# A change to a kernel

A Trainium2 kernel in raw Bass. Each change is traced through the code before it is run; then its result is given, and at the end why.

## The inputs

The reference program's inputs, by name, type and shape:

~~~text
L0_attn_x: float32 [8, 512, 128]
L0_attn_W_qkv: float32 [128, 384]
L0_ffn_gate_weight: float32 [32, 128]
L0_ffn_e_score_correction_bias: float32 [32]
L0_ffn_experts_gate_up: float32 [32, 128, 128]
L0_ffn_experts_down: float32 [32, 128, 64]
L0_ffn_shared_gate_w: float32 [128, 128]
L0_ffn_shared_up_w: float32 [128, 128]
L0_ffn_shared_down_w: float32 [128, 128]
L1_attn_q_w: float32 [128, 128]
L1_attn_q_b: float32 [128]
L1_attn_k_w: float32 [128, 128]
L1_attn_k_b: float32 [128]
L1_attn_v_w: float32 [128, 128]
L1_attn_v_b: float32 [128]
L1_attn_o_w: float32 [128, 128]
L1_attn_o_b: float32 [128]
L1_attn_qn_scale: float32 [128]
L1_attn_kn_scale: float32 [128]
L1_ffn_w_gate: int32 [384, 128]
L1_ffn_w_up: int32 [384, 128]
L1_ffn_w_down: int32 [128, 384]
~~~

## The kernel

This version passes the check below. Parts that the changes do not touch are left out, as marked.

~~~python
import math
from contextlib import ExitStack
import concourse.bass as bass
from concourse import mybir
F32 = mybir.dt.float32
F32R = mybir.dt.float32r
BF16 = mybir.dt.bfloat16
U32 = mybir.dt.uint32
I32 = mybir.dt.int32
ALU = mybir.AluOpType
ACT = mybir.ActivationFunctionType
AX = mybir.AxisListType
P = 128
NB = 8
T = 512
NT = T // P
H = 16
HD = P // H
HG = 4
NG = H // HG
CT = P // HG
PER_O = 2
NO = NG // PER_O
SLOT = CT // PER_O
PARTS = 3
PAIRS = 6
# ... lines 27 to 32 stand in the diff
NE = NG * NT
E = 32
EI = 64
NPAIR = E // 2
FF = NPAIR + 1
TOPG, TOPK, NGRP = 4, 6, 8
ROUTE_SCALE = 2.5
# ... lines 40 to 44 left out
WEIGHT_SCALE = 1.0 / 127.0
S1_N = H * NT
FB = 3
LATE = 8
HH = H // 2
V_AT, Q_AT, K_AT = 16, 24, 34
MT_AT = (48, 11)
OT_AT = (46, 9)
STATS_AT, NORM_AT = 16, 21
# ... lines 54 to 64 stand in the diff
TURNS = [t for n in range(S1_N) for t in [g for g, at in GUEST_AT.items() if at == n] + [n]]
BANK = {t: i % FB for i, t in enumerate(TURNS)}
def exists(turn, b):
    if not isinstance(b, int):
        return True
    if isinstance(turn, int):
        first, last = (1, NB) if turn < LATE else (0, NB - 1)
# ... lines 72 to 77 left out
def turn_before(turn, b):
    order = TURNS[:TURNS.index(turn)]
    for back in range(2):
# ... lines 81 to 83 left out
        order = TURNS
# ... lines 85 to 94 left out
def layernorm_buffers(ctx, nc, name):
    def sb(n, shape):
        return ctx.enter_context(nc.sbuf_tensor(f"{name}_{n}", shape, F32))
    def sem(n):
        return ctx.enter_context(nc.semaphore(f"{name}_{n}"))
# ... lines 100 to 109 left out
def layernorm_apply(nc, dve, g, ln, b, y):
    X = g["X"]
    dve.wait_ge(ln["pool"], 2 * b + 2)
    for k in range(NT):
        ins = nc.vector.tensor_scalar(X[:, b, k, :], y[:, k, :], ln["mv"][:, k, 0:1], ln["rstd"][:, k:k + 1],
                                      ALU.subtract, ALU.mult)
    ins.then_inc(ln["x_done"], 1)
def layernorm_apply_pool(nc, pool, g, ln, b, y, first=False):
# ... lines 118 to 122 left out
    nc.gpsimd.tensor_tensor(g["X"][:, b, :, :], y[:, :, :], ln["rstd"][:, :].unsqueeze(2).broadcast_to(spread),
                            ALU.mult).then_inc(ln["x_done"], 1)
# ... lines 125 to 139 left out
def divide_outputs(nc, att, n, o, rec, done):
    to, spread = outputs_of(att, n), [P, NT, HG, HD]
    for q in range(PER_O):
        ins = nc.vector.tensor_tensor(to[:, :, :, q, :], o[:, :, :, q, 0:HD],
# ... lines 144 to 149 left out
def write_pairs(sp, scratch, parts, n, done):
    dst = scratch.rearrange("r p t -> p r t")
    for k in range(2):
        src = parts[:, n, 0:2, :] if n == 0 else parts[:, n, 1 + k:2 + k, :].broadcast_to([P, 2, T])
        sp.dma_start(dst[:, 2 * k:2 * k + 2, :], src).then_inc(done, 16)
    sp.dma_start(dst[:, 4:6, :], parts[:, n, 0:3:2, :]).then_inc(done, 16)
def read_pairs(sp, scratch, dst, grp, done):
    for i in range(2):
        src = bass.AP(tensor=scratch.tensor, offset=(i * HH + 2 * grp) * T, ap=[[H * T, QKR], [1, 2 * T]])
        sp.dma_start(dst[HALF * i:HALF * i + QKR, 2 * grp:2 * grp + 2, :], src).then_inc(done, 16)
def split_in_parts(eng, ops, src, rest, parts, k, split, parts_done, zero=None):
# ... lines 161 to 183 left out
def attention0(outer, nc, g, x_t, w_qkv, load_more, more_in, e, m, wide):
    X, ident = g["X"], g["ident"]
    scratch = [[nc.dram_tensor(f"parts_{n}{i}", [PAIRS, P, T], BF16).ap() for i in range(2)] for n in "qk"]
    with ExitStack() as ctx:
        def sb(name, shape, dt=F32):
            return ctx.enter_context(nc.sbuf_tensor("a0_" + name, shape, dt))
        def sem(name):
            return outer.enter_context(nc.semaphore("a0_" + name))
# ... lines 192 to 200 left out
        qk, rest = (at_top(name, [P, 2, T], 2 * size + v_size * 4 + i * 2 * T * 4) for i, name in enumerate(("qk", "rest")))
        parts = e["parts0"]
        prob = sb("prob", [P, PSLOTS, UN, T])
        osb = [sb("osb0", [P, T]), e["dsb"]]
# ... lines 205 to 209 left out
        rec, att, ln = e["rec"], e["y"], e["ln0"]
        ps_s = ctx.enter_context(nc.psum_tensor("a0_ps_s", [P, 2, UN, T], F32))
        ps_f = ctx.enter_context(nc.psum_tensor("a0_ps_f", [P, FB, T], F32))
# ... lines 213 to 217 left out
        split, parts_done = sem("split"), sem("parts_done")
# ... lines 219 to 226 left out
        PARTS_C, OUT_C, MAX_C, MP_C = 2, 6 * 16, 2 * 16, 2
# ... lines 228 to 234 left out
        def _(sp):
# ... lines 236 to 241 left out
            def stack(b, p, grp, before=False):
                if before:
                    sp.wait_ge(s2_done, NU * (b - 2) + (grp + 1) * (NU // NG) + S2_C)
                for n, dst in ((0, qs), (1, ks)):
                    read_pairs(sp, scratch[n][p], dst[p], grp, stack_in[grp])
# ... lines 247 to 359 left out
                nc.tensor.matmul(ps_f[:, BANK["qk"[n]], :], w[:, n, :], xt[p][:, :], start=True,
                                 stop=True).then_inc((q_done, k_done)[n], 1)
# ... lines 362 to 524 left out
        def _(pool):
# ... lines 526 to 528 left out
            def split_max(b, half_no):
                k = 2 * b + half_no
                src = nmax[:, half_no, :, :]
# ... lines 532 to 636 left out
                nc.vector.tensor_copy(m["xh"][:, b, :], self.ps_x).then_inc(m["x_hi"], 1)
                dve.wait_ge(m["x_hi"], b + 1)
                nc.vector.tensor_tensor(m["xl"][:, b, :], self.ps_x, m["xh"][:, b, :],
                                        ALU.subtract).then_inc(m["x_free"], 1)
# ... lines 641 to 653 left out
            nc.gpsimd.tensor_tensor(m["xh"][:, b, :], xt, self.g["zero"][:, :].broadcast_to([P, T]),
                                    ALU.add).then_inc(m["x_split"], 1)
            pool.wait_ge(m["x_split"], 2 * i + 1)
            nc.gpsimd.tensor_tensor(m["xl"][:, b, :], xt, m["xh"][:, b, :], ALU.subtract).then_inc(m["x_split"], 1)
# ... lines 658 to 670 left out
class FirstOutput:
    def __init__(self, nc, g, e, m, osb, rec, att, ln, ot_done, rec_done, att_done, sum_done):
        self.nc, self.g, self.e, self.m, self.osb, self.rec, self.att, self.ln = nc, g, e, m, osb, rec, att, ln
# ... lines 674 to 681 left out
    def tensor(self, pe, ps, j):
        nc, m = self.nc, self.m
        if j == 5:
            pe.wait_ge(self.ln["x_done"], NB)
            pe.wait_ge(self.att_done, NO * NB + 1)
# ... lines 687 to 693 left out
                mm = nc.tensor.matmul(ps[:, k * E:(k + 1) * E], self.e["xt0"][:, k * P:(k + 1) * P], m["gate"][:, :],
                                      start=True, stop=True)
# ... lines 696 to 704 left out
    def vector(self, dve, ps, j):
        nc, e, m, rec, att = self.nc, self.e, self.m, self.rec, self.att
        last = NO * NB - 1
        if j == 0:
# ... lines 709 to 711 left out
            nc.vector.reciprocal(rec[:, :, :, :], o[:, :, :, :, HD]).then_inc(self.rec_done, 1)
# ... lines 713 to 717 left out
        if j == 6:
            dve.wait_ge(m["x_turned"], NB)
            nc.vector.tensor_copy(e["xt0"][:, :], ps).then_inc(m["x_copied"], 1)
            nc.vector.tensor_copy(m["xh"][:, NB - 1, :], ps).then_inc(m["x_hi"], 1)
        if j == 7:
            dve.wait_ge(m["x_hi"], NB - len(X_POOL))
            nc.vector.tensor_tensor(m["xl"][:, NB - 1, :], ps, m["xh"][:, NB - 1, :],
                                    ALU.subtract).then_inc(m["x_free"], 1)
    def gpsimd(self, pool, j):
        if j == 1:
            pool.wait_ge(self.att_done, NO * NB + 1)
            self.nc.gpsimd.tensor_tensor(self.att[:, :, :], self.att[:, :, :], self.X, ALU.add).then_inc(self.sum_done, 1)
        if j == 3:
            layernorm_pool(self.nc, pool, self.g, self.ln, NB - 1)
            layernorm_apply_pool(self.nc, pool, self.g, self.ln, NB - 1, self.att, first=True)
def attention1_early(ctx, nc, first, wide):
    def sem(name):
        return ctx.enter_context(nc.semaphore("a1_" + name))
# ... lines 736 to 748 stand in the diff
    e["dsb"] = ctx.enter_context(nc.sbuf_tensor("moe_dsb", [P, T], F32))
    e["rec"] = ctx.enter_context(nc.sbuf_tensor("a0_rec", [P, NT, HG, PER_O], F32))
    e["ln0"] = layernorm_buffers(ctx, nc, "a0")
    e["y"] = ctx.enter_context(nc.sbuf_tensor("moe_y", [P, NT, P], F32))
    e["ln"] = layernorm_buffers(ctx, nc, "moe")
    e["scratch"] = [[nc.dram_tensor(f"parts1_{n}{i}", [PAIRS, P, T], BF16).ap() for i in range(2)] for n in "qk"]
    for name in ("w_scaled", "x_step", "x_pow", "xr_done", "xrh_done", "f_done", "f_taken", "rope_done", "split",
                 "parts_done", "parts_out"):
        e[name] = sem(name)
# ... lines 758 to 766 stand in the diff
        self.ct_taken = ct_taken
    def tensor(self, pe, k):
        nc, g, e = self.nc, self.g, self.e
        f_done, f_taken, dst = e["f_done"], e["f_taken"], self.ps_t
        if k == HEAD_TURN:
            pe.wait_ge(self.t_taken, self.t_free)
            pe.wait_ge(e["xr_done"], 1)
# ... lines 774 to 781 stand in the diff
            pe.wait_ge(f_taken, i + 1)
            nc.tensor.matmul(dst, e["wh"][:, i, :], e["xrh"][:, :], start=True, stop=False)
# ... lines 784 to 790 stand in the diff
    def scalar(self, act, k):
        nc, e = self.nc, self.e
        if k == HEAD_TURN + 1:
# ... lines 794 to 807 stand in the diff
        nc, e, c = self.nc, self.e, self.c
        turned = e["turned"]
# ... lines 810 to 835 stand in the diff
    def vector(self, dve, k):
        nc, e, x0 = self.nc, self.e, self.g["X"][:, 0, :, :]
        x_step = e["x_step"]
        if k == HEAD_RMS:
            nc.vector.tensor_tensor(e["xr"][:, :, :], x0, x0, ALU.mult).then_inc(x_step, 2)
        if k == HEAD_RMS + 1:
            dve.wait_ge(x_step, 2)
            nc.vector.tensor_reduce(e["ms"][:, :], e["xr"][:, :, :], AX.X, ALU.add).then_inc(x_step, 1)
            dve.wait_ge(x_step, 3)
            nc.vector.tensor_scalar(e["ms"][:, :], e["ms"][:, :], 1.0 / P, RMS_EPS, ALU.mult,
                                    ALU.add).then_inc(x_step, 1)
        if k == HEAD_SCALE:
            dve.wait_ge(e["x_pow"], 1)
            nc.vector.tensor_tensor(e["xr"][:, :, :], x0, e["rr"][:, :].unsqueeze(2).broadcast_to([P, NT, P]),
                                    ALU.mult).then_inc(e["xr_done"], 1)
    def weights(self, dve, j):
        nc, e, c = self.nc, self.e, self.c
# ... lines 853 to 866 stand in the diff
        if k == HEAD_POW:
            pool.wait_ge(e["x_step"], 4)
            nc.gpsimd.tensor_tensor(e["rr"][:, :], e["ms"][:, :], self.g["neg_half"][:, :],
                                    ALU.pow).then_inc(e["x_pow"], 1)
    def sync(self, sp):
        e = self.e
        parts_to_dram(sp, e, 0, 0)
        load_stacks(sp, e, (e["qs0"], e["ks0"]), 0, 0)
def parts_to_dram(sp, e, b, p):
    for n in range(2):
        sp.wait_ge(e["parts_done"], 2 * b + n + 1 + PARTS_C)
        write_pairs(sp, e["scratch"][n][p], e["parts"], n, e["parts_out"])
def load_stacks(sp, e, dsts, b, p):
    sp.wait_ge(e["parts_out"], OUT_C * (b + 1) + OUT_C)
# ... lines 881 to 883 left out
def attention1(ctx, nc, g, c, e, xh, xl, ff):
    X, ident = g["X"], g["ident"]
    with ExitStack() as inner:
        def sb(name, shape, dt=F32):
            return ctx.enter_context(nc.sbuf_tensor("a1_" + name, shape, dt))
        def sem(name):
            return ctx.enter_context(nc.semaphore("a1_" + name))
        w, bqk, norm_scale, vb, ob, cos, sin = (c[n] for n in ATT1_SHAPES)
        xb, xr, ms, rr, xrh, xrl, wh, wl, turned, qk, rest, parts = (
            e[n] for n in ("xb", "xr", "ms", "rr", "xrh", "xrl", "wh", "wl", "turned", "qk", "rest", "parts"))
        xn = xb
        att_t = sb("att_t", [P, T])
        xt = [e["xt0"], sb("xt1", [P, T])]
# ... lines 897 to 900 left out
        osb = sb("osb", [P, 2, T])
        rec = sb("rec", [P, NT, HG, PER_O])
        att = sb("att", [P, NT, P])
        ln = layernorm_buffers(ctx, nc, "a1")
        ps_s = inner.enter_context(nc.psum_tensor("a1_ps_s", [P, 2, UN, T], F32))
        ps_f = inner.enter_context(nc.psum_tensor("a1_ps_f", [P, 2, T], F32))
        ps_o = inner.enter_context(nc.psum_tensor("a1_ps_o", [P, T], F32))
        ps_t = inner.enter_context(nc.psum_tensor("a1_ps_t", [P, NT, P], F32))
        x_step, x_pow, xr_done, xrh_done, f_done, f_taken, rope_done, split, parts_done, parts_out, stack_in = (
# ... lines 910 to 921 left out
        def _(sp):
# ... lines 923 to 928 left out
            for src, ints, _, _ in ff["weights"]:
                sp.dma_start(ints[:, :, :], src).then_inc(ff["in"], 16)
# ... lines 931 to 936 left out
        def _(act):
            def take(dst, src, ready, value, done):
                act.wait_ge(ready, value)
                nc.scalar.activation(dst, src, ACT.Copy).then_inc(done, 1)
            def take_o(b, n):
                act.wait_ge(ot_done, NO * b + n - 1 + OT_C)
                take(osb[:, n, :], ps_o[:, :], pv_done, NE * b + PER_O * NT * (n + 1) + PV_C, o_taken)
            def units(b, p, u0, u1, qk_on, front, back, tail):
                for u in range(u0, u1):
                    if back:
# ... lines 947 to 949 left out
                        nc.scalar.activation(prob[:, u % PSLOTS, :, :], ps_s[:, u % 2, :, :], ACT.Sigmoid,
                                             scale=float(HD) ** -0.5).then_inc(exp_done, 1)
                    if u % 16 == 1 and (back if u > 16 else tail):
                        take_o(*((b, u // 16 - 1) if u > 16 else (b - 1, NO - 1)))
# ... lines 954 to 956 left out
            take_o(NB - 1, NO - 1)
            nc.scalar.activation(e["table"][:, :], g["zero"][:, :], ACT.Silu)
        @block.tensor
        def _(pe):
            pe.sem_inc(s2_done, S2_C)
            pe.sem_inc(pv_done, PV_C)
            pe.sem_inc(ot_done, OT_C)
            def v_product(b, p):
# ... lines 965 to 971 stand in the diff
                    pe.wait_ge(x_step, 4 * b + 1)
                elif k == 1:
                    pe.wait_ge(xr_done, b + 1)
                    if v_too:
                        pe.wait_ge(v_taken, b)
                if k >= 2:
                    pe.wait_ge(f_taken, FN * b + max(k - 1, 2))
                if k < 2:
                    src = (xb, xr)[k]
                    for kt in range(NT):
                        mm = nc.tensor.transpose(ps_f[:, k, kt * P:(kt + 1) * P], src[:, kt, :], g["ident"][:, :])
                else:
                    dst = ps_f[:, k % 2, :]
                    nc.tensor.matmul(dst, wh[:, k - 2, :], xrh[:, :], start=True, stop=False)
                    nc.tensor.matmul(dst, wl[:, k - 2, :], xrh[:, :], start=False, stop=False)
                    mm = nc.tensor.matmul(dst, wh[:, k - 2, :], xrl[:, :], start=False, stop=True)
                mm.then_inc(f_done, 1)
            def s2(b, p, u):
                grp, kt, pair = u // (2 * NT), u // 2 % NT, u % 2
# ... lines 991 to 998 left out
            def pv(b, p, e):
                grp, kt = e // NT, e % NT
                if e == 0:
                    pe.wait_ge(v_taken, b + 1)
                if e % (PER_O * NT) == 0:
                    pe.wait_ge(o_taken, NO * b + grp // PER_O + O_C)
# ... lines 1005 to 1010 left out
            def turn_o(b, n):
                pe.wait_ge(o_taken, NO * b + n + 1 + O_C)
                if n == 0:
                    pe.wait_ge(x_parted, b + XP_C)
                else:
                    pe.wait_ge(att_done, NO * b + n + ATT_C)
                for qt in range(NT):
                    mm = nc.tensor.transpose(ps_t[:, qt, :], osb[:, n, qt * P:(qt + 1) * P], ident[:, :])
                mm.then_inc(ot_done, 1)
            def turn_all(b):
                pe.wait_ge(att_done, NO * (b + 1) + ATT_C)
                for kt in range(NT):
                    mm = nc.tensor.transpose(ps_t[:, kt, :], att[:, kt, :], ident[:, :])
                mm.then_inc(at_done, 1)
# ... lines 1025 to 1031 stand in the diff
                pe.wait_ge(xn_done, b + 1)
                pe.wait_ge(y_taken, b + 1 + Y_C)
                for kt in range(NT):
                    mm = nc.tensor.transpose(ps_t[:, kt, :], xn[:, kt, :], ident[:, :])
                mm.then_inc(x_turned, 1)
            def units(b, p, u0, u1, qk_on, front, back, tail):
                for u in range(u0, u1):
                    if front and u == (V_FIRST_AT if is_first(b) else V1_AT):
# ... lines 1040 to 1061 left out
        def _(dve):
# ... lines 1063 to 1065 left out
            def rms(b):
# ... lines 1067 to 1071 left out
                nc.vector.tensor_tensor(xr[:, :, :], xb[:, :, :], xb[:, :, :], ALU.mult).then_inc(x_step, 1)
                dve.wait_ge(x_step, c + 2)
                nc.vector.tensor_reduce(ms[:, :], xr[:, :, :], AX.X, ALU.add).then_inc(x_step, 1)
                dve.wait_ge(x_step, c + 3)
                nc.vector.tensor_scalar(ms[:, :], ms[:, :], 1.0 / P, RMS_EPS, ALU.mult, ALU.add).then_inc(x_step, 1)
            def scale_x(b):
                dve.wait_ge(x_pow, b + 1)
                nc.vector.tensor_tensor(xr[:, :, :], xb[:, :, :],
                                        rr[:, :].unsqueeze(2).broadcast_to([P, NT, P]), ALU.mult).then_inc(xr_done, 1)
            def take_front(b, p, k):
                dve.wait_ge(f_done, FN * b + k + 1)
                if k == 0:
                    nc.vector.tensor_copy(xt[p][:, :], ps_f[:, k, :]).then_inc(f_taken, 1)
                    return
                if k == 1:
                    nc.vector.tensor_copy(xrh[:, :], ps_f[:, k, :]).then_inc(xrh_done, 1)
# ... lines 1088 to 1103 stand in the diff
                if isinstance(b, int) and b < 2:
                    dve.wait_ge(cleared, 2 * b + 2)
                dve.wait_ge(v_done, b + 1)
                nc.vector.tensor_tensor(v_tiles(va[p])[:, :, :, 0:HD],
                                        ps_f[:, 1, :].rearrange("p (k h d) -> p k h d", k=NT, h=H),
                                        vb[:, :].rearrange("p (h d) -> p h d", h=H).unsqueeze(1).broadcast_to(
                                            [P, NT, H, HD]), ALU.add).then_inc(v_taken, 1)
            def divide(b, n):
                o = output_parts(ps_t[:, :, :].rearrange("p k d -> p (k d)"))
                dve.wait_ge(ot_done, NO * b + n + 1 + OT_C)
                nc.vector.tensor_scalar_add(rec[:, :, :, :], o[:, :, :, :, HD], RENORM_EPS).then_inc(rec_done, 1)
                dve.wait_ge(rec_done, 2 * (NO * b + n) + 1)
                nc.vector.reciprocal(rec[:, :, :, :], rec[:, :, :, :]).then_inc(rec_done, 1)
                dve.wait_ge(rec_done, 2 * (NO * b + n) + 2)
                divide_outputs(nc, att, n, o, rec, att_done)
            def take_all(b):
                dve.wait_ge(at_done, b + 1)
                nc.vector.tensor_copy(att_t[:, :], ps_t[:, :, :]).then_inc(at_taken, 1)
            def add_x(b):
                dve.wait_ge(y_done, b + 1)
                nc.vector.tensor_tensor(att[:, :, :], ps_t[:, :, :],
                                        ob[:, :].unsqueeze(1).broadcast_to([P, NT, P]), ALU.add).then_inc(y_taken, 1)
                dve.wait_ge(y_taken, b + 1 + Y_C)
                nc.vector.tensor_tensor(att[:, :, :], att[:, :, :], X[:, b, :, :], ALU.add).then_inc(sum_done, 1)
# ... lines 1128 to 1134 left out
            def part_x(b):
                src = ps_t[:, :, :].rearrange("p k d -> p (k d)")
                dve.wait_ge(x_turned, b + 1)
                nc.vector.memset(ln["gate"][:, :], 0.0)
                nc.vector.tensor_copy(xh[:, b, :], src).then_inc(x_hi, 1)
                dve.wait_ge(x_hi, b + 1)
                nc.vector.tensor_tensor(xl[:, b, :], src, xh[:, b, :], ALU.subtract).then_inc(x_parted, 1)
            def units(b, p, u0, u1, qk_on, front, back, tail):
                for u in range(u0, u1):
# ... lines 1144 to 1153 left out
                    if back and is_last(b) and u in FFN_W_AT:
                        if u == FFN_W_AT[0]:
                            dve.wait_ge(ff["in"], 16 * len(ff["weights"]))
                            dve.wait_ge(rope_done, 2 * NB + R_C)
# ... lines 1158 to 1177 left out
        def _(pool):
            for i in range(2):
                nc.gpsimd.memset(v_tiles(va[i])[:, :, :, HD + 1:CT], 0.0)
                nc.gpsimd.memset(va[i][:, 0:SLOT], 0.0).then_inc(cleared, 1)
                nc.gpsimd.memset(v_tiles(va[i])[:, :, :, HD:HD + 1], 1.0).then_inc(cleared, 1)
# ... lines 1183 to 1185 left out
            def split_qk(b, n):
                pool.wait_ge(parts_out, OUT_C * b + OUT_C)
                pool.wait_ge(rope_done, 2 * b + n + 1 + R_C)
                split_in_parts(pool, nc.gpsimd, qk[:, n, :], rest[:, :], parts[:, n, :, :], 2 * b + n, split,
                               parts_done, g["zero"][:, :].broadcast_to([P, T]))
# ... lines 1191 to 1194 left out
                    power(b + 2)
                    split_qk(b + 2, 0)
                    split_qk(b + 2, 1)
            layernorm_pool(nc, pool, g, e["ln"], NB - 1)
            power(1)
            layernorm_apply_pool(nc, pool, g, e["ln"], NB - 1, e["y"])
# ... lines 1201 to 1207 stand in the diff
                 y_done, y_taken, sum_done, x_turned, x_hi, x_parted):
        self.nc, self.g, self.w, self.ob, self.osb, self.rec, self.att, self.att_t, self.ln = (
            nc, g, w, ob, osb, rec, att, att_t, ln)
        self.xh, self.xl, self.ot_done, self.rec_done, self.att_done, self.at_done, self.at_taken = (
            xh, xl, ot_done, rec_done, att_done, at_done, at_taken)
        self.y_done, self.y_taken, self.sum_done, self.x_turned, self.x_hi, self.x_parted = (
            y_done, y_taken, sum_done, x_turned, x_hi, x_parted)
        self.X = g["X"][:, NB - 1, :, :]
    def tensor(self, pe, ps, k):
        nc, ident = self.nc, self.g["ident"]
        tiles = ps.rearrange("p (k d) -> p k d", k=NT)
        if k == 0:
            for qt in range(NT):
                mm = nc.tensor.transpose(tiles[:, qt, :], self.osb[:, qt * P:(qt + 1) * P], ident[:, :])
            mm.then_inc(self.ot_done, 1)
        if k == 1:
            pe.wait_ge(self.att_done, NO * NB + 1)
# ... lines 1225 to 1238 left out
    def vector(self, dve, ps, k):
        nc, g, ln, rec, att = self.nc, self.g, self.ln, self.rec, self.att
        tiles = ps.rearrange("p (k d) -> p k d", k=NT)
        last = NO * NB - 1
        if k == 0:
            o = output_parts(ps)
            dve.wait_ge(self.ot_done, last + 1 + 2)
            nc.vector.tensor_scalar_add(rec[:, :, :, :], o[:, :, :, :, HD], RENORM_EPS).then_inc(self.rec_done, 1)
            dve.wait_ge(self.rec_done, 2 * last + 1)
            nc.vector.reciprocal(rec[:, :, :, :], rec[:, :, :, :]).then_inc(self.rec_done, 1)
            dve.wait_ge(self.rec_done, 2 * last + 2)
            divide_outputs(nc, att, NO - 1, o, rec, self.att_done)
        if k == 1:
            dve.wait_ge(self.at_done, NB)
            nc.vector.tensor_copy(self.att_t[:, :], ps).then_inc(self.at_taken, 1)
        if k == 2:
            dve.wait_ge(self.y_done, NB)
            nc.vector.tensor_tensor(att[:, :, :], tiles, self.ob[:, :].unsqueeze(1).broadcast_to([P, NT, P]),
                                    ALU.add).then_inc(self.y_taken, 1)
            dve.wait_ge(self.y_taken, NB + 1)
            nc.vector.tensor_tensor(att[:, :, :], att[:, :, :], self.X, ALU.add).then_inc(self.sum_done, 1)
# ... lines 1260 to 1272 left out
def shared(ctx, nc, x, ident_in, fill):
    def sb(name, shape):
        return ctx.enter_context(nc.sbuf_tensor("g_" + name, shape, F32))
    def sem(name):
        return ctx.enter_context(nc.semaphore(name))
# ... lines 1278 to 1291 left out
def router_buffers(ctx, nc, g):
    def sb(name, shape, dt=F32):
        return ctx.enter_context(nc.sbuf_tensor("r_" + name, shape, dt))
# ... lines 1295 to 1298 left out
    r["weights"] = nc.dram_tensor("r_weights", [NB * E, T], F32).ap()
# ... lines 1300 to 1305 left out
NEVER, TAKEN = 3.0e38, -3.0e38
def route_step(nc, eng, ops, g, r, b, k):
# ... lines 1308 to 1310 left out
    def largest(values):
        v.memset(r["carrier"][:, :], 0.0)
        for t in range(NT):
            ins = v.max(r["top"][:, t, :], values[:, t, :])
        return ins
    def take_out(left, need, values):
        v.memset(r["carrier"][:, :], 0.0)
        for t in range(NT):
            ins = v.match_replace(left[:, t, :], need[:, t, :], values[:, t, :], TAKEN)
# ... lines 1320 to 1322 left out
    if k == 0:
        ins = v.tensor_scalar(e1[:, :, :], g["exp_logits"][:, bass.ds(b * NT, NT), :], 1.0, None, ALU.add)
    elif k == 1:
        ins = v.reciprocal(score[:, :, :], e1[:, :, :])
    elif k == 2:
        ins = v.tensor_tensor(sfc[:, :, :], score[:, :, :], g["bias"][:, :].unsqueeze(1).broadcast_to([P, NT, E]),
                              ALU.add)
    elif k == 3:
        ins = v.tensor_reduce(r["gmax"][:, :, :], sfc[:, :, :].rearrange(groups, g=NGRP), AX.X, ALU.max)
    elif k == 4:
        ins = largest(r["gmax"])
    elif k == 5:
        ins = v.tensor_copy(r["gneed"][:, :, 0:TOPG], r["top"][:, :, 0:TOPG])
    elif k == 6:
        ins = take_out(r["gleft"], r["gneed"], r["gmax"])
    elif k == 7:
        sfc_g = sfc[:, :, :].rearrange(groups, g=NGRP)
        ins = v.scalar_tensor_tensor(sfc_g, r["gleft"][:, :, :].unsqueeze(3).broadcast_to([P, NT, NGRP, E // NGRP]),
                                     TAKEN, sfc_g, ALU.is_equal, ALU.mult)
    elif k == 8:
        ins = largest(sfc)
    elif k == 9:
        ins = v.tensor_copy(r["need"][:, :, 0:TOPK], r["top"][:, :, 0:TOPK])
    elif k == 10:
        ins = take_out(r["left"], r["need"], sfc)
    elif k == 11:
        ins = v.scalar_tensor_tensor(score[:, :, :], r["left"][:, :, :], TAKEN, score[:, :, :], ALU.is_equal, ALU.mult)
    elif k == 12:
        ins = v.tensor_reduce(den[:, :], score[:, :, :], AX.X, ALU.add)
    elif k == 13:
        ins = v.tensor_scalar_add(den[:, :], den[:, :], 1e-20)
    elif k == 14:
        ins = v.reciprocal(den[:, :], den[:, :])
    elif k == 15:
        ins = v.scalar_tensor_tensor(score[:, :, :], score[:, :, :], ROUTE_SCALE,
                                     den[:, :].unsqueeze(2).broadcast_to([P, NT, E]), ALU.mult, ALU.mult)
    ins.then_inc(vec, 1)
def feed_forward(nc, g, name, n_un, xh, xl, wg, wu, wd, m, first, after):
    with ExitStack() as ctx:
        def sb(n, shape, dt=F32):
            return ctx.enter_context(nc.sbuf_tensor(f"{name}_{n}", shape, dt))
        def sem(n):
            return ctx.enter_context(nc.semaphore(f"{name}_{n}"))
# ... lines 1366 to 1369 left out
        RG = 3
# ... lines 1371 to 1380 left out
        ln = after[0]["ln"] if after else layernorm_buffers(ctx, nc, name)
        ps = ctx.enter_context(nc.psum_tensor(f"{name}_ps", [P, 8, T], F32))
        ps_g, ps_u, ps_d, ps_t = ps[:, 0:RG, :], ps[:, RG:2 * RG, :], ps[:, 6, :], ps[:, 7, :]
# ... lines 1384 to 1618 left out
                dve.sem_inc(head.e["rope_done"], R_C)
# ... lines 1620 to 1644 left out
                pool.sem_inc(head.e["parts_done"], PARTS_C)
# ... lines 1646 to 1648 left out
def last_stage(nc, g, last, xh, xl, wg, wu, wd, out):
    with ExitStack() as ctx:
        def sb(n, shape, dt=F32):
            return ctx.enter_context(nc.sbuf_tensor("ff_" + n, shape, dt))
        def sem(n):
            return ctx.enter_context(nc.semaphore("ff_" + n))
        X = g["X"]
        N, LAG, RG, RH = NB * NH3, 3, 3, 4
# ... lines 1657 to 1661 left out
        ln = layernorm_buffers(ctx, nc, "ff")
        ps = ctx.enter_context(nc.psum_tensor("ff_ps", [P, 8, T], F32))
# ... lines 1664 to 1782 left out
def prepare_ffn_weights(nc, dve, ff, w, n):
# ... lines 1784 to 1787 left out
    if n % 4 == 0:
        ins = nc.vector.tensor_copy(w, ints[:, :, :])
    elif n % 4 == 1:
        ins = nc.vector.tensor_scalar(w, w, WEIGHT_SCALE, None, ALU.mult)
    elif n % 4 == 2:
        ins = nc.vector.tensor_copy(hi[:, :, :], w)
    else:
        ins = nc.vector.tensor_tensor(lo[:, :, :], w, hi[:, :, :], ALU.subtract)
    ins.then_inc(done, 1)
def program(nc, ident, fill, x, x_t, w_qkv, gate_t, bias, wg, wu, wd, w1, b1, v_b, o_b, qn, kn, cos, sin,
            fg, fu, fd, out):
    with ExitStack() as ctx:
# ... lines 1800 to 1807 left out
        with ExitStack() as part:
            def sb(name, shape, dt=F32, ctx=part):
                return ctx.enter_context(nc.sbuf_tensor(name, shape, dt))
            def sem(name):
                return part.enter_context(nc.semaphore("moe_" + name))
            g["bias"], g["exp_logits"] = sb("moe_bias", [P, E]), sb("moe_exp", [P, NB * NT, E])
# ... lines 1814 to 1817 left out
            m["xh"], m["xl"] = (nc.alloc_sbuf_tensor_at(f"moe_x{n}", [P, NB, T], F32R, offset=wide + i * NB * T * 4)
                                for i, n in enumerate("hl"))
# ... lines 1820 to 1823 left out
            def load_moe(sp):
                for dst, src, done in zip(raw, (wg, wu, wd), m["w_in"]):
                    sp.dma_start(dst[:, :, :], src).then_inc(done, 16)
                sp.dma_start(m["gate"][:, :], gate_t).then_inc(moe_in, 16)
                sp.dma_start(g["bias"][:, :], bass.AP(tensor=bias.tensor, offset=0,
                                                      ap=[[0, P], [1, E]])).then_inc(moe_in, 16)
            def load_attention1(sp):
                for dst, src in ((c1["w"][:, :, :], w1), (c1["bqk"][:, :], b1), (c1["cos"][:, :], cos),
                                 (c1["sin"][:, :], sin), (c1["norm_scale"][:, 0:1], qn),
                                 (c1["norm_scale"][:, 1:2], kn),
                                 (c1["vb"][:, :], bass.AP(tensor=v_b.tensor, offset=0, ap=[[0, P], [1, P]])),
                                 (c1["ob"][:, :], bass.AP(tensor=o_b.tensor, offset=0, ap=[[0, P], [1, P]]))):
                    sp.dma_start(dst, src).then_inc(c1_in, 16)
# ... lines 1837 to 1847 left out
        with ExitStack() as part:
            def sb(name, shape, dt=F32):
                return part.enter_context(nc.sbuf_tensor(name, shape, dt))
            shape = [P, NH3, P]
            ff = {"in": part.enter_context(nc.semaphore("ff_in")), "done": part.enter_context(nc.semaphore("ff_done")),
                  "weights": [(src, sb("ff_i" + n, shape, I32), sb("ff_whi" + n, shape, F32R),
                               sb("ff_wlo" + n, shape, F32R)) for n, src in (("g", fg), ("u", fu), ("d", fd))]}
            xh, xl = sb("ff_xh", [P, NB, T], F32R), sb("ff_xl", [P, NB, T], F32R)
            last = attention1(part, nc, g, c1, early, xh, xl, ff)
            last_stage(nc, g, last, xh, xl, *(w[2:] for w in ff["weights"]), out)
def layouts(i):
    import numpy as np
    r = {}
    r["ident"] = np.eye(P, dtype=np.float32)
    r["fill"] = np.ones(HH * T).astype("bfloat16")
    x = np.asarray(i["L0_attn_x"])
    r["x"] = x
    r["x_t"] = np.ascontiguousarray(x.reshape(NB * T, P).T)
# ... lines 1866 to 1872 stand in the diff
    r["bias"] = np.asarray(i["L0_ffn_e_score_correction_bias"])
    gu = np.asarray(i["L0_ffn_experts_gate_up"])
    for n, (a, shared_w) in {"wg": (gu[:, :EI], i["L0_ffn_shared_gate_w"]),
                             "wu": (gu[:, EI:], i["L0_ffn_shared_up_w"])}.items():
        rows = np.concatenate([a.reshape(E * EI, P), np.asarray(shared_w)], 0)
        r[n] = np.ascontiguousarray(rows.T.reshape(P, FF, P))
    down = np.asarray(i["L0_ffn_experts_down"]).transpose(0, 2, 1).reshape(E * EI, P)
# ... lines 1880 to 1895 stand in the diff
    return r
def kernel(**inputs):
    import concourse.bacc as _bacc
    from concourse import mybir as _mybir
    from concourse.bass_utils import run_bass_kernel_spmd as _run
    nc = _bacc.Bacc("TRN2", target_bir_lowering=False, num_devices=1)
    arrays, args = {}, []
    for name, a in layouts(inputs).items():
        arrays[f"in_{name}"] = a
        args.append(nc.dram_tensor(f"in_{name}", a.shape, _mybir.dt.from_np(a.dtype), kind="ExternalInput").ap())
# ... lines 1906 to 1909 left out
~~~

## The check

Each version is built for the chip and then run in the instruction-level simulator with its race detector on. The run must end, and the outputs must be finite and agree with the reference within bounds. A version can fail by a data race, a semaphore race, a deadlock, NaN or inf, wrong values, a read of memory that it has not written, or a refusal by the build. The simulator fills memory that was never written with NaN and refuses most reads of bytes that still belong to an earlier tile. The race detector takes semaphore waits and drains, with what follows from them, as order. Queue order serves between TensorE's matmuls and transposes, except in the row-tile case below; on another engine it does not order a compute instruction's write after an earlier compute instruction's read, whatever the distance. It also counts as data races, when nothing orders them, two engines on one PSUM bank and 32-partition quadrant, reads included; two matmuls from different row tiles of one tiling mode into one bank and quadrant; and two Pool instructions in which different Q7 cores both read or both write the same 16 partitions, the cores being counted from each operand's start partition. A wait on an engine's compute instruction covers its earlier compute instructions. Most reads of SBUF or PSUM bytes last written under another tensor's name are refused, padding included.

## Change 1, to the kernel above

~~~diff
--- before.py
+++ after.py
@@ -27,6 +27,7 @@
 QKR = PAIRS * HD
 MXR = QKR + PARTS
 HALF = P // 2
+PAIR_DIMS = HD // 2
 UN = 2
 NU = NG * NT * (HG // UN)
 PSLOTS = 4
@@ -54,11 +55,11 @@
 LOOP_U = 12
 LOOP_U1 = 16
 V1_AT, RMS_AT, SCALE_AT = 2, 16, 19
-FRONT_AT = (18, 20, 22, 24, 26, 28)
-FIRST_AT, V_FIRST_AT = (3, 5, 7, 9, 11, 13), 15
+FRONT_AT = (18, 20, 24, 28)
+FIRST_AT, V_FIRST_AT = (3, 5, 8, 11), 15
 FFN_W_AT = range(LOOP_U1 + 2, LOOP_U1 + 14)
 TURN_AT, ALL_AT, PROJECT_AT, NORM1_AT, X_AT = 4, 6, 8, 10, 15
-ATT1_SHAPES = {"w": [P, 6, P], "bqk": [P, 4], "norm_scale": [P, 2], "vb": [P, P], "ob": [P, P], "cos": [P, T],
+ATT1_SHAPES = {"w": [P, 4, P], "bqk": [P, 2], "norm_scale": [P, 2], "vb": [P, P], "ob": [P, P], "cos": [P, T],
                "sin": [P, T]}
 GUEST_AT = {"v": V_AT, "q": Q_AT, "k": K_AT, "max0": MT_AT[0], "max1": MT_AT[1],
             "o0": OT_AT[0], "o1": OT_AT[1]}
@@ -736,13 +737,14 @@
     e, place = {}, first
     for name, shape, dt in (("xb", [P, NT, P], F32), ("xr", [P, NT, P], F32), ("ms", [P, NT], F32), ("rr", [P, NT], F32),
                             ("xrh", [P, T], F32R), ("xrl", [P, T], F32R), ("turned", [P, 2, T], F32),
-                            ("qk", [P, 2, T], F32), ("rest", [P, T], F32), ("parts", [P, 2, PARTS, T], BF16)):
+                            ("qk", [P, 2, T], F32), ("parts", [P, 2, PARTS, T], BF16)):
         e[name] = nc.alloc_sbuf_tensor_at("a1_" + name, shape, dt, offset=place)
         place += -(-math.prod(shape[1:]) * (2 if dt == BF16 else 4) // 32) * 32
     for i, name in enumerate(("qs0", "ks0")):
         e[name] = nc.alloc_sbuf_tensor_at("a1_" + name, [P, HH, T], BF16, offset=wide + i * NB * T * 4)
     home = nc.sbuf_base
-    for name, shape, dt in (("wh", [P, 4, P], F32R), ("wl", [P, 4, P], F32R), ("xt0", [P, T], F32)):
+    for name, shape, dt in (("wh", [P, 2, P], F32R), ("wl", [P, 2, P], F32R), ("xt0", [P, T], F32),
+                            ("rest", [P, T], F32)):
         e[name] = ctx.enter_context(nc.sbuf_tensor("a1_" + name, shape, dt))
     e["table"] = ctx.enter_context(nc.sbuf_tensor("a1_table", [P, 1], F32))
     e["parts0"] = nc.alloc_sbuf_tensor_at("a0_parts", [P, 2, PARTS, T], BF16, offset=home)
@@ -758,9 +760,15 @@
     e["head"] = [sem(f"head_{n}") for n in "qk"]
     e["stack_in"] = [[sem(f"stack_in{i}{j}") for j in range(NG)] for i in range(2)]
     return e
-PARTS_C, OUT_C, R_C, FN = 2, 6 * 16, 1, 6
-HEAD_RMS, HEAD_POW, HEAD_SCALE, HEAD_TURN, HEAD_Q, HEAD_X = 0, 2, 3, 6, 13, 17
+PARTS_C, OUT_C, R_C, FN = 2, 6 * 16, 1, 4
+HEAD_RMS, HEAD_POW, HEAD_SCALE, HEAD_TURN, HEAD_Q, HEAD_X = 0, 2, 3, 6, 13, 16
 HEAD_W = 12
+def rotary_products(nc, turned, ps, bias, cos, sin, taken):
+    nc.vector.scalar_tensor_tensor(turned[:, 0, :], ps, bias, cos[:, :], ALU.add, ALU.mult)
+    for to, src in ((0, HALF), (HALF, 0)):
+        ins = nc.vector.scalar_tensor_tensor(turned[to:to + HALF, 1, :], ps[src:src + HALF, :], bias[src:src + HALF, :],
+                                             sin[src:src + HALF, :], ALU.add, ALU.mult)
+    ins.then_inc(taken, 1)
 class Head:
     def __init__(self, nc, g, e, c, ps_t, t_taken, t_free, ct_taken):
         self.nc, self.g, self.e, self.c, self.ps_t, self.t_taken, self.t_free = nc, g, e, c, ps_t, t_taken, t_free
@@ -774,8 +782,8 @@
             for kt in range(NT):
                 mm = nc.tensor.transpose(dst[:, kt * P:(kt + 1) * P], e["xr"][:, kt, :], g["ident"][:, :])
             mm.then_inc(f_done, 1)
-        if HEAD_Q <= k < HEAD_Q + 4:
-            i = k - HEAD_Q
+        if k in (HEAD_Q, HEAD_Q + 2):
+            i = (k - HEAD_Q) // 2
             pe.wait_ge(e["w_scaled"], 4)
             if i == 0:
                 pe.wait_ge(self.ct_taken, NB)
@@ -784,7 +792,7 @@
             nc.tensor.matmul(dst, e["wl"][:, i, :], e["xrh"][:, :], start=False, stop=False)
             nc.tensor.matmul(dst, e["wh"][:, i, :], e["xrl"][:, :], start=False, stop=True).then_inc(f_done, 1)
         if k == HEAD_X:
-            pe.wait_ge(f_taken, 5)
+            pe.wait_ge(f_taken, 3)
             for kt in range(NT):
                 mm = nc.tensor.transpose(dst[:, kt * P:(kt + 1) * P], g["X"][:, 0, kt, :], g["ident"][:, :])
             mm.then_inc(f_done, 1)
@@ -794,14 +802,14 @@
             act.wait_ge(e["f_done"], 1)
             nc.scalar.activation(e["xrh"][:, :], self.ps_t, ACT.Copy).then_inc(e["xrh_done"], 1)
         if k == HEAD_X + 1:
-            act.wait_ge(e["f_done"], 6)
+            act.wait_ge(e["f_done"], 4)
             nc.scalar.activation(e["xt0"][:, :], self.ps_t, ACT.Copy).then_inc(e["f_taken"], 1)
         for n in range(2):
             hi = 2 * n
-            if k == HEAD_Q + 3 + 2 * n:
+            if k == HEAD_Q + 2 + 2 * n:
                 act.wait_ge(e["rope_done"], n + 1 + R_C)
                 nc.scalar.activation(e["parts"][:, n, hi, :], e["qk"][:, n, :], ACT.Copy).then_inc(e["head"][n], 1)
-            if k == HEAD_Q + 6 + 2 * n:
+            if k == HEAD_Q + 5 + 2 * n:
                 act.wait_ge(e["head"][n], 2)
                 nc.scalar.activation(e["parts"][:, n, 1, :], e["rest"][:, :], ACT.Copy).then_inc(e["head"][n], 1)
     def vector_first(self, dve, k):
@@ -810,26 +818,23 @@
         if k == HEAD_TURN + 2:
             dve.wait_ge(e["xrh_done"], 1)
             nc.vector.tensor_tensor(e["xrl"][:, :], self.ps_t, e["xrh"][:, :], ALU.subtract).then_inc(e["f_taken"], 1)
-        if HEAD_Q + 1 <= k < HEAD_Q + 5:
-            i = k - HEAD_Q - 1
-            dve.wait_ge(e["f_done"], i + 2)
-            if i == 2:
-                dve.wait_ge(e["rope_done"], 1 + R_C)
-            nc.vector.scalar_tensor_tensor(turned[:, i % 2, :], self.ps_t, c["bqk"][:, i:i + 1],
-                                           c[("cos", "sin")[i % 2]][:, :], ALU.add, ALU.mult).then_inc(e["f_taken"], 1)
-            if i % 2:
-                dve.wait_ge(e["f_taken"], i + 2)
-                nc.vector.tensor_tensor(e["qk"][:, i // 2, :], turned[:, 0, :], turned[:, 1, :],
-                                        ALU.add).then_inc(e["rope_done"], 1)
+        if k in (HEAD_Q + 1, HEAD_Q + 3):
+            n = (k - HEAD_Q) // 2
+            dve.wait_ge(e["f_done"], n + 2)
+            if n:
+                dve.wait_ge(e["rope_done"], n + R_C)
+            rotary_products(nc, turned, self.ps_t, c["bqk"][:, n:n + 1], c["cos"], c["sin"], e["f_taken"])
+            dve.wait_ge(e["f_taken"], n + 2)
+            nc.vector.tensor_tensor(e["qk"][:, n, :], turned[:, 0, :], turned[:, 1, :], ALU.add).then_inc(e["rope_done"], 1)
         for n in range(2):
             hi, lo = 2 * n, 2 - 2 * n
-            if k == HEAD_Q + 5 + 2 * n:
+            if k == HEAD_Q + 4 + 2 * n:
                 dve.wait_ge(e["head"][n], 1)
                 if n:
                     dve.wait_ge(e["parts_done"], 1 + PARTS_C)
                 nc.vector.tensor_tensor(e["rest"][:, :], e["qk"][:, n, :], e["parts"][:, n, hi, :],
                                         ALU.subtract).then_inc(e["head"][n], 1)
-            if k == HEAD_Q + 7 + 2 * n:
+            if k == HEAD_Q + 6 + 2 * n:
                 dve.wait_ge(e["head"][n], 3)
                 nc.vector.tensor_tensor(e["parts"][:, n, lo, :], e["rest"][:, :], e["parts"][:, n, 1, :],
                                         ALU.subtract).then_inc(e["parts_done"], 1)
@@ -853,14 +858,14 @@
         w, w_scaled = c["w"], e["w_scaled"]
         if j == HEAD_W:
             for n in range(2):
-                nc.vector.tensor_scalar(w[:, 2 * n:2 * n + 2, :], w[:, 2 * n:2 * n + 2, :],
+                nc.vector.tensor_scalar(w[:, n, :], w[:, n, :],
                                         c["norm_scale"][:, n:n + 1], None, ALU.mult).then_inc(w_scaled, 1)
         if j == HEAD_W + 1:
             dve.wait_ge(w_scaled, 2)
-            nc.vector.tensor_copy(e["wh"][:, :, :], w[:, 0:4, :]).then_inc(w_scaled, 1)
+            nc.vector.tensor_copy(e["wh"][:, :, :], w[:, 0:2, :]).then_inc(w_scaled, 1)
         if j == HEAD_W + 2:
             dve.wait_ge(w_scaled, 3)
-            nc.vector.tensor_tensor(e["wl"][:, :, :], w[:, 0:4, :], e["wh"][:, :, :],
+            nc.vector.tensor_tensor(e["wl"][:, :, :], w[:, 0:2, :], e["wh"][:, :, :],
                                     ALU.subtract).then_inc(w_scaled, 1)
     def gpsimd(self, pool, k):
         nc, e = self.nc, self.e
@@ -965,7 +970,7 @@
                 pe.wait_ge(f_taken, FN * (b + 1))
                 for kt in range(NT):
                     mm = nc.tensor.matmul(ps_f[:, 1, kt * P:(kt + 1) * P], xt[p][:, kt * P:(kt + 1) * P],
-                                          w[:, 4, :], start=True, stop=True)
+                                          w[:, 2, :], start=True, stop=True)
                 mm.then_inc(v_done, 1)
             def front_use(b, p, k, v_too):
                 if k == 0:
@@ -1025,7 +1030,7 @@
             def project(b):
                 pe.wait_ge(at_taken, b + 1)
                 for kt in range(NT):
-                    mm = nc.tensor.matmul(ps_t[:, kt, :], att_t[:, kt * P:(kt + 1) * P], w[:, 5, :],
+                    mm = nc.tensor.matmul(ps_t[:, kt, :], att_t[:, kt * P:(kt + 1) * P], w[:, 3, :],
                                           start=True, stop=True)
                 mm.then_inc(y_done, 1)
             def turn_x_next(b):
@@ -1088,16 +1093,12 @@
                     dve.wait_ge(xrh_done, b + 1)
                     nc.vector.tensor_tensor(xrl[:, :], ps_f[:, k, :], xrh[:, :], ALU.subtract).then_inc(f_taken, 1)
                     return
-                n = (k - 2) // 2
-                if k % 2 == 0:
-                    dve.wait_ge(parts_done, 2 * b + n - 1 + PARTS_C)
-                    dve.wait_ge(rope_done, 2 * b + n + R_C)
-                nc.vector.scalar_tensor_tensor(turned[:, k % 2, :], ps_f[:, k % 2, :], bqk[:, k - 2:k - 1],
-                                               (cos, sin)[k % 2][:, :], ALU.add, ALU.mult).then_inc(f_taken, 1)
-                if k % 2:
-                    dve.wait_ge(f_taken, FN * b + k + 1)
-                    nc.vector.tensor_tensor(qk[:, n, :], turned[:, 0, :], turned[:, 1, :],
-                                            ALU.add).then_inc(rope_done, 1)
+                n = k - 2
+                dve.wait_ge(parts_done, 2 * b + n - 1 + PARTS_C)
+                dve.wait_ge(rope_done, 2 * b + n + R_C)
+                rotary_products(nc, turned, ps_f[:, n, :], bqk[:, n:n + 1], cos, sin, f_taken)
+                dve.wait_ge(f_taken, FN * b + k + 1)
+                nc.vector.tensor_tensor(qk[:, n, :], turned[:, 0, :], turned[:, 1, :], ALU.add).then_inc(rope_done, 1)
             def take_v(b, p):
                 if not isinstance(b, int) or b >= 2:
                     dve.wait_ge(pv_done, NE * (b - 1) + PV_C)
@@ -1201,7 +1202,7 @@
             split_qk(1, 0)
             split_qk(1, 1)
             walk(pool, units, LOOP_U1, False)
-    return LastOutput(nc, g, w[:, 5, :], ob, osb[:, NO - 1, :], rec, att, att_t, ln, xh[:, NB - 1, :], xl[:, NB - 1, :],
+    return LastOutput(nc, g, w[:, 3, :], ob, osb[:, NO - 1, :], rec, att, att_t, ln, xh[:, NB - 1, :], xl[:, NB - 1, :],
                       ot_done, rec_done, att_done, at_done, at_taken, y_done, y_taken, sum_done, x_turned, x_hi, x_parted)
 class LastOutput:
     def __init__(self, nc, g, w, ob, osb, rec, att, att_t, ln, xh, xl, ot_done, rec_done, att_done, at_done, at_taken,
@@ -1866,7 +1867,6 @@
     dims, at = np.divmod(np.arange(P), H)
     heads = at % HH * 2 + at // HH
     order = heads * HD + dims
-    turned = heads * HD + (dims ^ 1)
     w = np.asarray(i["L0_attn_W_qkv"])
     r["w_qkv"] = np.ascontiguousarray(np.concatenate([w[:, :P][:, order], w[:, P:2 * P][:, order], w[:, 2 * P:]], 1))
     r["gate_t"] = np.ascontiguousarray(np.asarray(i["L0_ffn_gate_weight"]).T)
@@ -1880,16 +1880,19 @@
     down = np.concatenate([down, np.asarray(i["L0_ffn_shared_down_w"]).T], 0)
     r["wd"] = np.ascontiguousarray(down.reshape(FF, P, P).transpose(1, 0, 2))
     q, k, v, o = (np.asarray(i[f"L1_attn_{n}_w"]).T for n in "qkvo")
-    r["w1"] = np.ascontiguousarray(np.stack([q[:, order], q[:, turned], k[:, order], k[:, turned], v, o], 1))
+    dims = dims % PAIR_DIMS * 2 + dims // PAIR_DIMS
+    order = heads * HD + dims
+    r["w1"] = np.ascontiguousarray(np.stack([q[:, order], k[:, order], v, o], 1))
     qb, kb = np.asarray(i["L1_attn_q_b"]), np.asarray(i["L1_attn_k_b"])
-    r["b1"] = np.ascontiguousarray(np.stack([qb[order], qb[turned], kb[order], kb[turned]], 1))
+    r["b1"] = np.ascontiguousarray(np.stack([qb[order], kb[order]], 1))
     r["v_b"], r["o_b"] = np.asarray(i["L1_attn_v_b"]), np.asarray(i["L1_attn_o_b"])
     r["qn"] = np.asarray(i["L1_attn_qn_scale"]).reshape(P, 1)
     r["kn"] = np.asarray(i["L1_attn_kn_scale"]).reshape(P, 1)
     inv = (1.0 / np.float32(10000.0) ** (np.arange(0, HD, 2, dtype=np.float32) / np.float32(HD))).astype(np.float32)
     freq = inv[dims % (HD // 2)][:, None] * np.arange(T, dtype=np.float32)[None, :]
     r["cos"] = np.cos(freq).astype(np.float32)
-    r["sin"] = (np.sin(freq) * np.where(dims % 2, 1, -1)[:, None]).astype(np.float32)
+    sin = (np.sin(freq) * np.where(dims % 2, 1, -1)[:, None]).astype(np.float32)
+    r["sin"] = np.ascontiguousarray(np.concatenate([sin[HALF:], sin[:HALF]]))
     for n, a in (("fg", "gate"), ("fu", "up")):
         r[n] = np.ascontiguousarray(np.asarray(i["L1_ffn_w_" + a]).T.reshape(P, NH3, P))
     r["fd"] = np.ascontiguousarray(np.asarray(i["L1_ffn_w_down"]).T.reshape(NH3, P, P).transpose(1, 0, 2))
~~~

### Trace

1. The diff, hunk by hunk.
- Constants: `PAIR_DIMS` = 4. `FRONT_AT` and `FIRST_AT` go from six to four entries. `w` becomes [P, 4, P] and `bqk` [P, 2].
- `attention1_early`: `rest` leaves the chain placed at `first`, so `parts` moves down 2048 B. `wh` and `wl` halve, and `rest` joins the `home` group.
- `FN` 6 to 4, `HEAD_X` 17 to 16, new `rotary_products`.
- `Head.tensor`, `scalar`, `vector_first`, `weights`: two products instead of four, with new step numbers and counts of `f_done` and `f_taken`.
- `attention1`: `w[:, 2, :]` and `w[:, 3, :]` for v and o; `take_front` handles k = 2, 3; `LastOutput` gets `w[:, 3, :]`.
- `layouts`: layer 1 dims reordered, `turned` columns dropped, `sin` halves exchanged.

2. Arithmetic of the new layout. Row p formerly held dim p // 16, giving 0..7. The new `dims % 4 * 2 + dims // 4` gives 0, 2, 4, 6 on rows 0..63 and 1, 3, 5, 7 on rows 64..127. `heads` depends on p % 16 only, so rows p and p + 64 share a head, and their dims are d and d ^ 1. The partner needed by the old `q[:, turned]` is therefore exactly 64 rows away.

3. Does each half get its own sine? For `to, src` = 0, 64 the operands are `ps[64:128]`, `bias[64:128]` and `sin[64:128]`. The stored array is `[sin[HALF:], sin[:HALF]]`, so its rows 64..127 are the original rows 0..63, the sines of output rows 0..63, sign -1 for even dims. The second pass takes stored rows 0..63, the originals 64..127, sign +1. The bias is the partner's, as `qb[turned]` was. `cos` follows the new `dims`, with `inv[dims % 4]` unchanged in meaning. The value equals the old one.

4. Could the new order leak into something else? `w_qkv` is formed before `dims` is reassigned. v and o are not permuted by `order`. `read_pairs` takes rows with stride `H * T`, so head slot `at` and all dims 0..7 in stored order; q and k share that order, and a dot product does not depend on it. `w1` stacks q, k, v, o: indices 0, 1, 2, 3 match `w[:, n, :]`, `w[:, 2, :]` and `w[:, 3, :]`. The norm scale multiplies input rows, which were not permuted.

5. Are the new operands legal? The half instruction reads PSUM at partition 64, SBUF `sin` at 64 and the pointer scalar at 64, and writes SBUF at 0. The Trainium skill's VectorE page has the compiler compare the start partitions of the SBUF inputs, pointer scalar included; both are 64, or both 0. Output start is not among the compared operands. Only one tensor input is in PSUM. 64 partitions from 64 end at 127. Each two-SBUF-input hang condition needs two SBUF tensor inputs in different quadrants; here there is one. The final add reads both from partition 0. Closed.

6. `home` space. `parts0` is 2 × 3 × 512 × 2 = 6144 B at `home`. Old group: 2048 + 2048 + 2048 = 6144. New: 1024 + 1024 + 2048 + 2048 = 6144. So `parts0` still lies exactly under the group and no later allocation slides beneath it. `xt0` now sits at 2048..4096, over part 2 of q and part 0 of k, instead of k's parts 1 and 2. Its first printed write is in `FirstOutput` j == 6, after the last block's outputs, which need scores from both stacks, which need both `write_pairs` to have completed. `rest` is written whole by DVE before ACT reads it.

7. The `first` chain: 2048 + 2048 + 32 + 32 + 2048 + 2048 + 4096 + 4096 = 16448, a multiple of 32; `parts` now starts there and the chain ends 2048 B lower. Bytes 16448..18496 are now first written by ACT (`parts[:, 0, 0, :]`), not by DVE as `rest`. That ACT write follows `rope_done` from DVE, itself after DVE's earlier writes in the chain, so DVE's order carries over. What lay beneath, and how `first` is computed, is left out.

8. Head on PE and DVE. `f_done`: turn 1, q 2 (k = 13), k 3 (k = 15), X 4 (k = 16). `f_taken`: `xrl` 1, q 2 (k = 14), k 3 (k = 16), `xt0` 4. PE at 15 waits `f_taken` 2; at 16 waits 3, given by DVE at the same step 16. Is that a cycle? The old pair was also in one step (17 and 17), and DVE's step 16 needs only `f_done` 3 from PE's step 15. No head wait runs backwards. The bank `ps_t` is read three times before the one `then_inc(taken, 1)` on the last instruction, which covers the earlier two.

9. Head's parts. `rope_done` 2 at k = 14 and 3 at k = 16; ACT reads at 15 and 17, waiting 2 and 3. `rest`: DVE at 17, ACT 18, DVE 19 for n = 0. At k = 19 the loop does n = 0's `lo` first, then n = 1 waits `parts_done` 1 + PARTS_C before rewriting `rest`. ACT then at 20, DVE at 21. For n = 1 `turned` is rewritten after `rope_done` ≥ 2, the end of n = 0's add. `weights` still gives 2 + 1 + 1 = 4.

10. `attention1`, b = 1: `f_taken` starts at 4 = FN. k = 0 gives 5, k = 1 gives 6. PE for k = 2 and k = 3 waits 4 + max(k - 1, 2) = 6: `xrh`, `xrl` ready and both banks free. `dst` is `ps_f[:, k % 2]`, banks 0 and 1; DVE reads `ps_f[:, n]`, n = 0, 1, the same. The add waits 4 + k + 1 = 7 and 8. b = 4: 16 before, 18 for PE, 19 and 20 after. b = 7: 28 before, 32 last.

11. Reuse waits. n = 0 with b = 1 waits `parts_done` 2 - 1 + 2 = 3; two from the pool's start count and two from the head give 4. n = 1 waits 4. `rope_done` 2b + n + 1 covers the last reader of `turned`. The last total is 17 = 2 · NB + R_C, as the FFN weight wait asks. A block still adds two.

12. Banks between blocks. `front_use` k = 0 of the next block writes bank 0 behind `v_product`, which waits `FN * (b + 1)`, all four takes. In the first block, V at u = 15 comes after `FIRST_AT`. If that product is block 0's, its own wait of 4 would not cover bank 1's k = 3 read; the callers are left out, so any additional wait there cannot be read. The distance from the last front grew from 2 to 4 units. Distance is no order, and this stays open rather than proved.

13. Unseen callers of `FRONT_AT` could fail by a literal six or a literal count; no printed line does so. In the printed lines every former 5 and 6 for `f_taken` and `f_done` became 3 and 4.

14. Weighing. No fault follows from the printed lines. The riskiest new access is the cross-half read `ps[64:128]` written to `turned[0:64, 1, :]`: its value is closed by the exchanged `sin`, its order by `ins.then_inc(taken, 1)` and the wait on `FN * b + k + 1`. The residue is a race in the first block's V step or a literal in an omitted line. The forecast is that the check passes.

Verdict before the run: it passes the check (chance of passing: 86 in 100).

### Result

The version passed the check.

## Why change 1 passed

A near version failed with a data race:

~~~text
RaceCondition: Single-core race (core 0)
WRITE(moe_y) without proper synchronization with prior op READ(a0_parts_61) which is Pool instruction #31, but this WRITE is only synchronized with Pool instructions through #24.
Prior Instruction I-4124 :  PL TensorTensor wait:S[a0_split]>=R[Pool_tmp_4121] out=[dt.float32@a0_rest_91_set+512:[[1024, 128], [1, 512]]] in=[dt.float32@a0_qk_90_set+512:[[1024, 128], [1, 512]], dt.bfloat16@a0_parts_61_set+2560:[[3072, 128], [1, 512]]] op=AluOpType.subtract  update:S[a0_split]++1
[cut]
~~~

From that version to this one:

~~~diff
--- before.py
+++ after.py
@@ -738,5 +738,5 @@
     for name, shape, dt in (("xb", [P, NT, P], F32), ("xr", [P, NT, P], F32), ("ms", [P, NT], F32), ("rr", [P, NT], F32),
                             ("xrh", [P, T], F32R), ("xrl", [P, T], F32R), ("turned", [P, 2, T], F32),
-                            ("qk", [P, 2, T], F32), ("rest", [P, T], F32), ("parts", [P, 2, PARTS, T], BF16)):
+                            ("qk", [P, 2, T], F32), ("parts", [P, 2, PARTS, T], BF16)):
         e[name] = nc.alloc_sbuf_tensor_at("a1_" + name, shape, dt, offset=place)
         place += -(-math.prod(shape[1:]) * (2 if dt == BF16 else 4) // 32) * 32
@@ -744,7 +744,7 @@
         e[name] = nc.alloc_sbuf_tensor_at("a1_" + name, [P, HH, T], BF16, offset=wide + i * NB * T * 4)
     home = nc.sbuf_base
-    for name, shape, dt in (("wh", [P, 2, P], F32R), ("wl", [P, 2, P], F32R), ("xt0", [P, T], F32)):
+    for name, shape, dt in (("wh", [P, 2, P], F32R), ("wl", [P, 2, P], F32R), ("xt0", [P, T], F32),
+                            ("rest", [P, T], F32)):
         e[name] = ctx.enter_context(nc.sbuf_tensor("a1_" + name, shape, dt))
-    e["y"] = ctx.enter_context(nc.sbuf_tensor("moe_y", [P, NT, P], F32))
     e["table"] = ctx.enter_context(nc.sbuf_tensor("a1_table", [P, 1], F32))
     e["parts0"] = nc.alloc_sbuf_tensor_at("a0_parts", [P, 2, PARTS, T], BF16, offset=home)
@@ -752,4 +752,5 @@
     e["rec"] = ctx.enter_context(nc.sbuf_tensor("a0_rec", [P, NT, HG, PER_O], F32))
     e["ln0"] = layernorm_buffers(ctx, nc, "a0")
+    e["y"] = ctx.enter_context(nc.sbuf_tensor("moe_y", [P, NT, P], F32))
     e["ln"] = layernorm_buffers(ctx, nc, "moe")
     e["scratch"] = [[nc.dram_tensor(f"parts1_{n}{i}", [PAIRS, P, T], BF16).ap() for i in range(2)] for n in "qk"]
~~~

The riskiest place is the space under `a0_parts`. `e["parts0"]` is placed at `home` and spans 2 × 3 × 512 × 2 = 6144 B, on top of whatever is allocated there first. Halving `wh` and `wl` shrinks the old group of 2048 + 2048 + 2048 to 1024 + 1024 + 2048 = 4096 B. The added `("rest", [P, T], F32)` restores 6144 B.

The near version filled the gap with `moe_y`, allocated before `a1_table`, so it lay on bytes 4096..6144. `attention0` uses that buffer as its output: `rec, att, ln = e["rec"], e["y"], e["ln0"]`. It is therefore written while `a0_parts` is still in use. The message shows a Pool subtraction reading `a0_parts` from element 2560, byte 5120, which is `parts[:, 1, 2, :]`. The `moe_y` write was ordered only through Pool #24, not #31. The writer is likely `divide_outputs` on the Vector engine; the message does not name it.

The rule comes from the check and the message: a compute instruction's write needs waits or drains, with what follows from them, that order it after another engine's earlier read of those bytes. Here `moe_y` comes after `ln0`, beyond `a0_parts`. The layer 1 `rest` is first written in the head, long after the attention-0 splits, and this run reports no race on it.

The half-row products hold because `sin` is stored with halves exchanged and `ins.then_inc(taken, 1)` sits on the last PSUM read.

On a chip. No chip run of this version is shown, and a pass in the simulator leaves that open.

The trace in hindsight. The forecast was right. Step 6 decided it: both groups total 6144 B, so "no later allocation slides beneath it", which is exactly what the near version broke. It checked `xt0` against the stacks but did not order the first write of `rest` against the readers of `a0_parts`; the passing run covers that.

Step 7 is false in one detail: "Bytes 16448..18496 are now first written by ACT (`parts[:, 0, 0, :]`)". That slice holds 512 × 2 = 1024 B, 16448..17472; bytes 17472..18496 are `parts[:, 0, 1, :]`, also written by ACT, five head steps after `HEAD_Q`.

Steps 7, 12 and 13 rested on left-out lines. The result settles them under the checker: no race under `first`, none at the first block's V product, no stale literal.

To carry over. When buffers that an overlay placed at `home` relies on are shrunk, add up the group in bytes again and check which tensor now falls under the overlay and whether its writes are ordered after the overlay's last readers.
